# A change to a kernel

A Trainium2 kernel in raw Bass. Each change is traced through the code before it is run; then its result is given, and at the end why.

## The inputs

The reference program's inputs, by name, type and shape:

~~~text
x: float32 [32, 128, 256]
ctx_1024: float32 [32, 128, 256]
L0_xattn_igate_w: float32 [8, 768]
L0_xattn_igate_b: float32 [8]
L0_xattn_fgate_w: float32 [8, 768]
L0_xattn_fgate_b: float32 [8]
L0_xattn_out_w: float32 [256]
L0_ffn_gate_w: float32 [256, 8]
L0_ffn_w1: float32 [8, 256, 1024]
L0_ffn_b1: float32 [8, 1024]
L0_ffn_w2: float32 [8, 1024, 256]
L0_ffn_b2: float32 [8, 256]
~~~

## The kernel

This version passes the check below. Parts that the changes do not touch are left out, as marked.

~~~python
from contextlib import ExitStack
import concourse.bass as bass
from concourse import mybir
ALU = mybir.AluOpType
ACT = mybir.ActivationFunctionType
AX = mybir.AxisListType.X
F32 = mybir.dt.float32
F16 = mybir.dt.float16
BF16 = mybir.dt.bfloat16
I32 = mybir.dt.int32
P = 128
EPS = 1e-6
# ... lines 13 to 15 left out
class Chain:
    def __init__(self, sem, per_step):
        self.sem, self.per_step, self.base, self.n = sem, per_step, 0, 0
    def begin(self, step):
        self.base, self.n = step * self.per_step, 0
    def inc(self, ins):
        self.n += 1
        ins.then_inc(self.sem, 1)
    def wait(self, eng):
        eng.wait_ge(self.sem, self.base + self.n)
    def link(self, eng, ins):
        self.inc(ins)
        self.wait(eng)
    def end(self):
        assert self.n == self.per_step, (self.n, self.per_step)
def build(nc, x, ctx_in, igate_w, igate_b, fgate_w, fgate_b, out_w, gate_w, w1, b1, w2, b2, out):
    NB, S, D = x.shape
    NH = igate_b.shape[0]
    DH = D // NH
    HG = P // DH
    KC = D // P
    NE, _, F = w1.shape
    FC = F // P
    SB = 4
    NSTEP = NB // SB
    T = NB * S
    G = SB * NH
# ... lines 43 to 46 left out
    PAD_ROW = NE * T
    TABLE = NE * T + P
# ... lines 49 to 55 stand in the diff
    out_rows = out.rearrange("b s d -> (b s) d")
    xf_dram = nc.dram_tensor("xf_rows", (T, D), F32, kind="Internal").ap()
    xf_step = xf_dram.rearrange("(g j s) d -> g s j d", j=SB, s=S)
# ... lines 59 to 65 left out
    with ExitStack() as ctx:
        def sb(name, shape, dt=F32):
            return ctx.enter_context(nc.sbuf_tensor(name, shape, dt))
        def sem(name):
# ... lines 70 to 76 stand in the diff
        qkT = sb("q_and_k_transposed", [P, 2, SB, 2 * KC, P])
        E = sb("decay_slots", [P, SB, NH, P])
        Hs = sb("h_slots", [P, SB, NH, DH + 1])
        work = sb("work", [P, SB, D])
        stage = sb("weight_stage", [P, 2, PW])
        ident = sb("ident", [P, P])
# ... lines 83 to 89 stand in the diff
        wgr = E[:, 2, 0, 0:6 * KC * NH].rearrange("p (c o) -> p c o", c=3 * KC)
        graw = E[:, 3, 0, 0:2 * NH].rearrange("p (a h) -> p a h", a=2)
        b1raw = E[0:NE * FC, 1, 0, :]
        wg = sb("gate_w_sum", [P, 2 * KC, 2 * NH])
        gw = sb("router_w", [P, KC, NE])
        b1T = sb("b1_turned", [P, NE, FC])
# ... lines 96 to 110 stand in the diff
        lnv = sb("ln_var", [P, SB])
        rs = sb("rstd", [P, SB])
        nt1 = sb("newton", [P, SB])
        vsum = sb("v_sum", [P, SB, NH])
        gs = sb("gates", [P, SB, 2, NH])
        nabs = sb("minus_abs_f", [P, SB, NH])
        ex1 = sb("exp_f", [P, SB, NH])
        lsg = sb("log_sigmoid", [P, SB, NH])
        csb = sb("log_f_sum", [P, G])
        acol = sb("i_minus_sum", [P, 2, G])
        arun = sb("running_max", [G, P])
        mld = sb("max_log_d", [P, G])
        en = sb("exp_minus_max", [P, 2, SB, NH])
# ... lines 124 to 126 left out
        hv = sb("h_var", [P, G])
        hln = ssq
        ht = nabs[:, :, :].rearrange("p j h -> p (j h)")
        hy = sb("h_rstd", [P, G])
        m1 = sb("top1", [P, SB])
        kmax = sb("key_max", [P, SB])
        m2 = sb("top2", [P, SB])
        mask = sb("chosen", [P, SB, NE], BF16)
        p2 = sb("exp_top2", [P, SB])
# ... lines 136 to 150 left out
        ps_s = ctx.enter_context(nc.psum_tensor("scores", [P, HG, 512], F32))
        ps_h = ctx.enter_context(nc.psum_tensor("pv", [P, 512], F32))
        ps_m = ctx.enter_context(nc.psum_tensor("gate_bank", [P, 512], F32))
        ps_x = ctx.enter_context(nc.psum_tensor("route_bank", [P, 512], F32))
# ... lines 155 to 157 left out
        ps_aT = ps_m[0:G, 128:128 + P]
# ... lines 159 to 162 left out
        s_held = sem("held")
        s_const = sem("const_in")
        s_c0 = sem("zeroed")
        s_cp = sem("pool_consts")
        s_tab0 = sem("table_fill")
# ... lines 168 to 174 stand in the diff
        s_lo = sem("weights_low")
        c_dn = Chain(sem("dve_next"), DVE_NEXT)
# ... lines 177 to 182 stand in the diff
        s_vc = sem("v_ready")
        s_tq = sem("qk_turned")
# ... lines 185 to 192 left out
        s_run = sem("running_max_ready")
# ... lines 194 to 204 left out
        s_hve = sem("h_var_ready")
        s_hy = sem("h_rstd_guess")
        s_ve2 = sem("var2_ready")
        s_rs2 = sem("rstd2_guess")
        s_x1 = sem("x1_ready")
        s_xf = sem("xf_ready")
        s_xo = sem("x1_written")
        s_xfo = sem("xf_written")
        s_xt = sem("xf_turned")
        s_xe = sem("xf_turned_in_sbuf")
        s_lg = sem("logits_ready")
        s_m2 = sem("top2_ready")
        s_p2 = sem("exp_top2_ready")
        s_mk = sem("chosen_ready")
        s_rk = sem("rank_ready")
        s_rec = sem("records_ready")
        s_sc = sem("table_scattered")
# ... lines 222 to 236 stand in the diff
                for o, gate in ((0, igate_w), (NH, fgate_w)):
# ... lines 238 to 251 stand in the diff
                def weights(n_half, half):
                    src = (w1_dram, w2_dram)[half]
                    dst = stage[:, half, :]
                    if half:
                        dst = dst.rearrange("p (c d) -> p c d", d=D)
                    sp.dma_start(dst, src[n_half]).then_inc(s_w[half], 16)
# ... lines 258 to 306 stand in the diff
            def _(pool):
                pool.sem_inc(s_rf, 1)
                pool.sem_inc(s_xfo, 16)
                tab0 = stage[:, 0, 0:2 * TB].rearrange("p (n w) -> p n w", w=2)
                pool.iota(tab0[:, :, 0:1].bitcast(I32), [[0, TB]], base=T, channel_multiplier=0).then_inc(s_tab0, 1)
                pool.memset(tab0[:, :, 1:2], 0.0).then_inc(s_tab0, 1)
                pool.memset(ident[:, :], 0.0).then_inc(s_c0, 1)
# ... lines 314 to 323 left out
                pool.memset(low[:, :], -3e38).then_inc(s_cp, 1)
                for p in range(2):
                    pool.memset(vaug[:, p, :, :, DH:DH + 1], 1.0).then_inc(s_cp, 1)
                pool.iota(it_rev[:, :, :], [[0, SB], [-1, NE]], base=NE, channel_multiplier=0).then_inc(s_cp, 1)
                pool.iota(it_base[:, :], [[T, NE]], base=0, channel_multiplier=0).then_inc(s_cp, 1)
                pool.iota(it_tok[:, :], [[S, SB]], base=0, channel_multiplier=1).then_inc(s_cp, 1)
                pool.wait_ge(s_tab, 16)
                big = pool.to_reg(BIG)
                def masks(step):
                    g = number(step)
                    for j in range(SB):
                        pool.wait_ge(s_e[j], (g + 1) * 16)
                        pool.sem_inc(s_held, 1)
                        pool.affine_select(out=E[:, j, :, :], in_=E[:, j, :, :], compare_op=ALU.is_ge, fill=big,
# ... lines 338 to 347 stand in the diff
                        for k in range(2):
                            pool.indirect_dma_start(
                                table, bass.IndirectOffsetOnAxis(ap=sloti[:, j, k:k + 1], axis=0),
                                rec[:, j, k, :], None, bounds_check=TABLE - 1,
# ... lines 352 to 358 stand in the diff
                def rsqrt_guess(var, ln, y, chain, ready, done, count):
                    act.wait_ge(ready, count)
                    chain.link(act, act.activation(ln, var, ACT.Ln))
                    act.activation(y, ln, ACT.Exp, scale=-0.5).then_inc(done, 1)
                def next_guess(step):
                    c_an.begin(number(step))
                    rsqrt_guess(ve[:, :], lnv[:, :], rs[:, :], c_an, s_ve, s_rs, number(step) + 1)
                def turned(step, j):
                    g = number(step)
                    act.wait_ge(s_tq, g * SB + j + 1)
                    act.activation(qkT[:, step[1], j, :, :].rearrange("p c t -> p (c t)"), ps_t[:, :],
                                   ACT.Copy).then_inc(s_te, 1)
                def log_sigmoid(step):
                    g = number(step)
                    act.wait_ge(s_na, g + 1)
                    c_an.link(act, act.activation(ex1[:, :, :], nabs[:, :, :], ACT.Exp))
                    act.activation(lsg[:, :, :], ex1[:, :, :], ACT.Ln, bias=1.0).then_inc(s_ln, 1)
                    c_an.end()
                def exp_minus_max(step):
                    g = number(step)
                    act.wait_ge(s_mld, g + 1)
                    for j in range(SB):
                        ins = act.activation(
                            en[:, step[1], j, :].rearrange("p (u k) -> p k u", u=KC),
                            mld[:, j * NH:(j + 1) * NH].rearrange("p (k u) -> p k u", u=KC), ACT.Exp, scale=-1.0)
                    ins.then_inc(s_en, 1)
                def decay(step, j):
# ... lines 386 to 391 left out
                    ins.then_inc(s_ee, 1)
                def weights_high(step, n):
                    g, half, q = number(step), n % 2, n // 2
                    act.wait_ge(s_w[half], (g * 2 + (q + 1)) * 16)
                    if half == 0:
                        dst = w1s[:, bass.ds(g, 1), 0, q, :].rearrange("p a f -> p (a f)")
                    else:
                        dst = w2s[:, bass.ds(g, 1), 0, q * (FC // 2):(q + 1) * (FC // 2), :].rearrange(
                            "p a c d -> p (a c d)")
                    act.activation(dst, stage[:, half, :], ACT.Copy, scale=W_SCALE).then_inc(s_hi, 1)
                def h_out(step, j):
                    g = number(step)
                    act.wait_ge(s_pv, g * SB + j + 1)
                    h = ps_h[:, 0:NH * (DH + 1)].rearrange("p (h e) -> p h e", h=NH)
                    act.activation(Hs[:, j, :, :], h, ACT.Copy)
                    act.activation(work[:, j, :].rearrange("p (h e) -> p h e", h=NH), h[:, :, 0:DH],
                                   ACT.Square).then_inc(s_hev, 1)
                def prologue(step):
                    next_guess(step)
                    for j in range(SB):
                        turned(step, j)
                    log_sigmoid(step)
# ... lines 414 to 455 stand in the diff
                pe.wait_ge(s_const, 16 * (2 * HG + 5))
                for c in range(3 * KC):
                    ins = pe.transpose(ps_x[:, 16 * c:16 * c + 16], wraw[:, c * P:(c + 1) * P],
                                       ident[0:2 * NH, 0:2 * NH])
                ins = pe.transpose(ps_x[:, 256:256 + NE * FC], b1raw, ident[0:NE * FC, 0:NE * FC])
                ins.then_inc(s_wt, 1)
                def turn(step, j):
                    g = number(step)
                    pe.wait_ge(s_qn, g * SB + j + 1)
# ... lines 465 to 467 left out
                    for c in range(KC):
                        ins = pe.transpose(ps_t[:, (KC + c) * P:(KC + c + 1) * P],
                                           ctxb[:, j, c * P:(c + 1) * P], ident[:, :])
                    ins.then_inc(s_tq, 1)
                def gates(step, first):
                    g = number(step)
                    if not first:
                        pe.wait_ge(s_mld, g)
                    pe.wait_ge(s_cd, 1)
                    pe.wait_ge(s_te, g * SB + SB + 1)
                    for j in range(SB):
                        for c in range(2 * KC):
                            ins = pe.matmul(ps_m[:, j * 2 * NH:(j + 1) * 2 * NH], qkT[:, step[1], j, c, :], wg[:, c, :],
                                            start=(c == 0), stop=(c == 2 * KC - 1))
                    ins.then_inc(s_gt, 1)
                def log_f_sum(step):
                    g = number(step)
# ... lines 485 to 492 stand in the diff
                def scores(step, j):
                    g = number(step)
                    pe.wait_ge(s_cm, g * SB + j + 1)
                    for u in range(KC):
                        for k in range(HG):
                            r = slice(DH * k, DH * k + DH)
                            ins = pe.matmul(ps_s[:, k, u * P:(u + 1) * P], qkT[r, step[1], j, KC + u, :],
                                            qkT[r, step[1], j, u, :], start=True, stop=True)
                    ins.then_inc(s_s, 1)
                def times_v(step, j):
# ... lines 503 to 505 left out
                    for u in range(KC):
                        for k in range(HG):
                            h = u * HG + k
# ... lines 509 to 531 stand in the diff
                    for d in range(1, SB):
                        pe.matmul(ps_rank[:, d * NE:], ones[:, :], chosen[:, 0:(SB - d) * NE], start=False,
                                  stop=(d == SB - 1))
                    for j in range(SB):
                        ins = pe.matmul(ps_tot, ones[:, :], mask[:, j, :], start=(j == 0), stop=(j == SB - 1))
                    ins.then_inc(s_rk, 1)
                def prologue(step):
                    for j in range(SB):
# ... lines 540 to 567 stand in the diff
                    dve.sem_inc(s, n)
                dve.wait_ge(s_cp, 10)
                dve.wait_ge(s_wt, 1)
                c_cd = Chain(sem("dve_setup"), 0)
# ... lines 572 to 583 left out
                dve.sem_inc(s_cd, 1)
# ... lines 585 to 588 left out
                def stats(c, src, parts, mean_var, var_eps, ready):
                    for j in range(SB):
                        c.inc(dve.bn_stats(parts[:, j, :], src[:, j, :]))
                    c.wait(dve)
                    dve.sem_inc(s_held, 1)
                    for j in range(SB):
                        c.inc(dve.bn_aggr(mean_var[:, j, :], parts[:, j, :]))
                    c.wait(dve)
# ... lines 597 to 613 stand in the diff
                    vs = vsum[:, :, :].rearrange("p j h -> p (j h)")
                    c_dn.link(dve, dve.tensor_reduce(vs, ctx_h, AX, ALU.add))
# ... lines 616 to 622 stand in the diff
                    bias = gbias[:, :, :].rearrange("p a h -> p (a h)").unsqueeze(1).broadcast_to([P, SB, 2 * NH])
                    c_dn.link(dve, dve.tensor_tensor(gs[:, :, :, :].rearrange("p j a h -> p j (a h)"),
# ... lines 625 to 642 stand in the diff
                def weights_low(step, n):
                    g, half, q = number(step), n % 2, n // 2
# ... lines 645 to 653 left out
                def c_of(step, j):
                    g = number(step)
                    dve.wait_ge(s_s, g * SB + j + 1)
                    dve.wait_ge(s_ee, g * SB + j + 1)
                    c = E[:, j, :, :].rearrange("p (k u) s -> p k (u s)", u=KC)
                    dve.scalar_tensor_tensor(out=c, in0=ps_s[:, :, 0:KC * P], scalar=QK_SCALE, in1=c,
# ... lines 660 to 665 stand in the diff
                    c.inc(dve.tensor_reduce(ssq[:, :], sq, AX, ALU.add))
                    rows = Hs[:, :, :, DH]
# ... lines 668 to 676 left out
                    dve.tensor_scalar(hv[:, :], hv[:, :], LN_EPS, None, ALU.add).then_inc(s_hve, 1)
                    dve.wait_ge(s_hy, g + 1)
                    refine(c, hv[:, :], hy[:, :], ht[:, :])
                    c.link(dve, dve.tensor_tensor(hy[:, :], hy[:, :], rn[:, :], ALU.mult))
                    h = Hs[:, :, :, :].rearrange("p j h e -> p (j h) e")[:, :, 0:DH]
# ... lines 682 to 707 stand in the diff
                                                         in1=revidx[:, :, :], op0=ALU.is_equal, op1=ALU.mult))
                    c.link(dve, dve.tensor_reduce(kmax[:, :], key[:, :, :], AX, ALU.max))
                    c.link(dve, dve.tensor_tensor(oh1[:, :, :], key[:, :, :], wide(kmax[:, :]), ALU.is_equal))
                    c.link(dve, dve.scalar_tensor_tensor(out=dl2[:, :, :], in0=oh1[:, :, :], scalar=-BIG,
                                                         in1=dl[:, :, :], op0=ALU.mult, op1=ALU.add))
                    dve.tensor_reduce(m2[:, :], dl2[:, :, :], AX, ALU.max).then_inc(s_m2, 1)
                    dve.wait_ge(s_m2, g + 1)
                    c.link(dve, dve.tensor_tensor(key[:, :, :], dl2[:, :, :], wide(m2[:, :]), ALU.is_equal))
                    c.link(dve, dve.tensor_tensor(key[:, :, :], key[:, :, :], revidx[:, :, :], ALU.mult))
# ... lines 717 to 722 stand in the diff
                    c.link(dve, dve.tensor_scalar(den[:, :], p2[:, :], 1.0, None, ALU.add))
# ... lines 724 to 734 left out
                    for oh, t in ((oh1, tmp1), (oh2, tmp2)):
                        c.inc(dve.tensor_tensor(t[:, :, :], oh[:, :, :], rsum[:, :, :], ALU.mult))
                    c.wait(dve)
                    for k, t in enumerate((tmp1, tmp2)):
# ... lines 739 to 776 stand in the diff
            "p a (w c t) -> p a w c t", w=2, c=FC)
        xh = normed[:, 0:2, :].bitcast(F16).rearrange("p a (w c t) -> p a w c t", w=2, c=KC)
# ... lines 779 to 785 left out
        c_tl = Chain(sem("tile_list_steps"), 0)
# ... lines 787 to 818 left out
        with nc.Block() as block:
            @block.sync
            def _(sp):
                sp.dma_start(b2r, b2.partition_broadcast(P)).then_inc(s_b2, 16)
                sp.wait_ge(s_tl, 2)
                def ids(tr, ahead, dst, sems, wait=None):
                    row = sp.value_load(rowi[0:1, bass.ds(tr.t + ahead, 1)], min_val=0, max_val=PAD_ROW)
                    if wait is not None:
# ... lines 827 to 843 left out
            def _(pool):
                pool.sem_inc(s_af, FREE0)
# ... lines 846 to 848 left out
                def gather(tr, ahead):
                    k = tr.slot(ahead)
                    pool.wait_ge(s_ig[k], tr.landed(ahead))
                    pool.sem_inc(s_held, 1)
# ... lines 853 to 855 left out
                def add_rows(tr):
                    k = tr.slot(-1)
                    pool.wait_ge(s_y, tr.t + Y0)
                    pool.sem_inc(s_held, 1)
# ... lines 860 to 863 left out
                    pool.sem_inc(s_af, 1)
# ... lines 865 to 877 left out
            def _(pe):
                def turn_rows(tr, ahead):
# ... lines 880 to 883 left out
                    ins.then_inc(s_xT, 1)
                def layer1(tr, expert):
                    half = FC // 2
                    for f in range(FC):
# ... lines 888 to 893 left out
                        if f % half == half - 1:
                            ins.then_inc(s_l1, 1)
                def layer2(tr, expert):
# ... lines 897 to 904 left out
                    ins.then_inc(s_l2, 1)
                pe.sem_inc(s_l2, L20)
# ... lines 907 to 925 left out
            def _(act):
                act.sem_inc(s_ge, GE0)
                act.wait_ge(s_tl, 2)
                def turn(tr, first, left):
# ... lines 930 to 935 left out
                    for half in range(2):
# ... lines 937 to 941 left out
                        ins.then_inc(s_ge, 1)
# ... lines 943 to 1033 left out
~~~

## The check

Each version is built for the chip and then run in the instruction-level simulator with its race detector on. The run must end, and the outputs must be finite and agree with the reference within bounds. A version can fail by a data race, a semaphore race, a deadlock, NaN or inf, wrong values, a read of memory that it has not written, or a refusal by the build. The simulator fills memory that was never written with NaN and refuses most reads of bytes that still belong to an earlier tile. The race detector takes semaphore waits and drains, with what follows from them, as order. Queue order serves between TensorE's matmuls and transposes, except in the row-tile case below; on another engine it does not order a compute instruction's write after an earlier compute instruction's read, whatever the distance. It also counts as data races, when nothing orders them, two engines on one PSUM bank and 32-partition quadrant, reads included; two matmuls from different row tiles of one tiling mode into one bank and quadrant; and two Pool instructions in which different Q7 cores both read or both write the same 16 partitions, the cores being counted from each operand's start partition. A wait on an engine's compute instruction covers its earlier compute instructions. Most reads of SBUF or PSUM bytes last written under another tensor's name are refused, padding included.

## Change 1, to the kernel above

~~~diff
--- before.py
+++ after.py
@@ -49,7 +49,7 @@
     TB = TABLE // P
     LOOP_TURNS = (NT - 3) // 4
     assert 4 * LOOP_TURNS + 3 == NT
-    DVE_NEXT, DVE_HERE, ACT_NEXT, ACT_HERE = 14, 47, 2, 2
+    DVE_NEXT, DVE_HERE, DVE_LAST, ACT_NEXT, ACT_HERE, ACT_LAST = 14, 13, 34, 2, 1, 1
     xs_dram = x.rearrange("(g j) s d -> g s j d", j=SB)
     ctx_dram = ctx_in.rearrange("(g j) s d -> g s j d", j=SB)
     out_dram = out.rearrange("(g j) s d -> g s j d", j=SB)
@@ -70,7 +70,8 @@
             return ctx.enter_context(nc.semaphore(name))
         w1s = sb("w1_halves", [P, NE, 2, KC, F], F16)
         w2s = sb("w2_halves", [P, NE, 2, FC, D], F16)
-        xbuf = sb("x_slots", [P, 2, SB, D])
+        xin = sb("x_to_norm", [P, SB, D])
+        xres = sb("x_residual", [P, SB, D])
         ctxb = sb("ctx_slots", [P, SB, D])
         normed = sb("normed", [P, SB, D])
         vaug = sb("v_centred_and_one", [P, 2, SB, NH, DH + 1])
@@ -83,7 +84,7 @@
         tri = sb("tri", [P, P])
         tri_s = sb("tri_strict", [P, P], BF16)
         ones = sb("ones", [P, P], BF16)
-        low = sb("low", [G, P])
+        low = sb("low", [G, 1])
         outw = sb("out_w_rows", [P, D])
         gbias = sb("gate_bias_rows", [P, 2, NH])
         wraw = E[0:2 * NH, 0, :, :].rearrange("p a c -> p (a c)")[:, 0:3 * D]
@@ -96,15 +97,15 @@
         revidx = sb("rev_index", [P, SB, NE])
         ebase = sb("expert_base", [P, NE])
         tok = sb("token_ids", [P, SB])
-        h_flat = Hs[:, :, :, :].rearrange("p j h e -> p (j h e)")
-        dl, key, oh1, oh2, dl2, rsum, tmp1, tmp2 = (
-            h_flat[:, n * SB * NE:(n + 1) * SB * NE].rearrange("p (j e) -> p j e", j=SB) for n in range(8))
-        it_rev = dl.bitcast(I32)
-        it_base = h_flat[:, 64:64 + NE].bitcast(I32)
-        it_tok = h_flat[:, 96:96 + SB].bitcast(I32)
+        h_flat = sb("routing_work", [P, 5 * SB * NE])
+        dl, key, oh1, oh2, dl2 = (
+            h_flat[:, n * SB * NE:(n + 1) * SB * NE].rearrange("p (j e) -> p j e", j=SB) for n in range(5))
+        rsum, tmp1, tmp2 = dl, key, dl2
+        it_rev, it_base, it_tok = dl.bitcast(I32), key[:, 0, :].bitcast(I32), oh1[:, 0, 0:SB].bitcast(I32)
         v_flat = vaug[0:1, :, :, :, :].rearrange("p a j h e -> p (a j h e)")
         exf, pastf, rowf, jf, it_j, rowi, exi = (v_flat[:, n * NL:(n + 1) * NL] for n in range(7))
         it_j, rowi, exi = (a.bitcast(I32) for a in (it_j, rowi, exi))
+        xT = ctxb[:, :, :].rearrange("p j (c t) -> p j c t", c=KC)
         st = sb("bn_parts", [P, SB, 6])
         mv = sb("mean_var", [P, SB, 2])
         ve = sb("var_eps", [P, SB])
@@ -168,7 +169,8 @@
         s_tab = sem("table_written")
         s_wt = sem("gate_w_transposed")
         s_cd = sem("dve_consts")
-        s_x = [sem(f"x_in{p}") for p in range(2)]
+        s_x = sem("x_in")
+        s_xr = sem("x_residual_in")
         s_ctx = sem("ctx_in")
         s_w = [sem(f"weights_in{p}") for p in range(2)]
         s_hi = sem("weights_high")
@@ -177,6 +179,8 @@
         c_dh = Chain(sem("dve_here"), DVE_HERE)
         c_an = Chain(sem("act_next"), ACT_NEXT)
         c_ah = Chain(sem("act_here"), ACT_HERE)
+        c_dl = Chain(sem("dve_last"), DVE_LAST)
+        c_al = Chain(sem("act_last"), ACT_LAST)
         s_ve = sem("var_ready")
         s_rs = sem("rstd_guess")
         s_qn = sem("q_normed")
@@ -222,15 +226,14 @@
         s_rf = sem("records_free")
         def number(step):
             return step[0] * 2 + step[1]
-        def after(step):
-            return (step[0] + step[1], 1 - step[1])
-        def run_steps(eng, prologue, body):
+        def run_steps(eng, prologue, body, epilogue):
             prologue((0, 0))
+            body(None, (0, 0), (0, 1))
             with eng.Fori(0, NSTEP // 2 - 1) as i:
-                body((i, 0), True)
-                body((i, 1), True)
-            body((NSTEP // 2 - 1, 0), True)
-            body((NSTEP // 2 - 1, 1), False)
+                body((i, 0), (i, 1), (i + 1, 0))
+                body((i, 1), (i + 1, 0), (i + 1, 1))
+            body((NSTEP // 2 - 1, 0), (NSTEP // 2 - 1, 1), None)
+            epilogue((NSTEP // 2 - 1, 1))
         with nc.Block() as block:
             @block.sync
             def _(sp):
@@ -238,14 +241,15 @@
                     for r in range(HG):
                         sp.dma_start(wraw[o + KC * r:o + KC * r + KC, :], gate[r::HG, :]).then_inc(s_const, 16)
                 sp.dma_start(b1raw, b1.rearrange("e (c p) -> (e c) p", p=P)).then_inc(s_const, 16)
-                sp.dma_start(xbuf[:, 0, :, :], xs_dram[0]).then_inc(s_x[0], 16)
+                sp.dma_start(xin[:, :, :], xs_dram[0]).then_inc(s_x, 16)
                 sp.dma_start(ctxb[:, :, :], ctx_dram[0]).then_inc(s_ctx, 16)
-                sp.dma_start(xbuf[:, 1, :, :], xs_dram[1]).then_inc(s_x[1], 16)
+                sp.dma_start(xres[:, :, :], xs_dram[0]).then_inc(s_xr, 16)
                 sp.dma_start(gw[:, :, :], gate_w.rearrange("(k p) e -> p k e", p=P)).then_inc(s_const, 16)
                 sp.dma_start(outw[:, :], out_w.partition_broadcast(P)).then_inc(s_const, 16)
                 for a, gate in ((0, igate_b), (1, fgate_b)):
                     sp.dma_start(graw[:, a, :], gate.partition_broadcast(P)).then_inc(s_const, 16)
                 sp.wait_ge(s_tab0, 2)
+                sp.sem_inc(s_held, 1)
                 sp.dma_start(table.rearrange("(p n) w -> p n w", p=P),
                              stage[:, 0, 0:2 * TB].bitcast(I32).rearrange("p (n w) -> p n w", w=2)).then_inc(s_tab, 16)
                 sp.wait_ge(s_tab, 16)
@@ -258,49 +262,76 @@
                 def scans(step, free):
                     g = number(step)
                     sp.wait_ge(s_run, g + 1)
+                    sp.sem_inc(s_held, 1)
                     sp.dma_start(scan_dram[g], arun[:, :]).then_inc(s_scan, 16)
                     sp.wait_ge(s_scan, (g + 1) * 16)
                     for j in range(SB):
                         if free:
                             sp.wait_ge(s_pv, g * SB + (j + 1 - SB))
+                        sp.sem_inc(s_held, 1)
                         sp.dma_start(E[:, j, :, :],
                                      scan_dram[g, j * NH:j * NH + NH, :].partition_broadcast(P)).then_inc(s_e[j], 16)
-                def prologue(step):
-                    weights(0, 0)
-                    weights(0, 1)
-                    scans(step, False)
-                def body(step, more):
+                def load_x(step):
+                    g = number(step)
+                    sp.wait_ge(s_qn, g * SB)
+                    sp.sem_inc(s_held, 1)
+                    sp.dma_start(xin[:, :, :], xs_dram[g]).then_inc(s_x, 16)
+                def load_ctx(step, first):
+                    g = number(step)
+                    sp.wait_ge(s_tq, g * SB)
+                    sp.wait_ge(s_vc, g)
+                    if not first:
+                        sp.wait_ge(s_lg, g - 1)
+                    sp.sem_inc(s_held, 1)
+                    sp.dma_start(ctxb[:, :, :], ctx_dram[g]).then_inc(s_ctx, 16)
+                def write_xf(step):
+                    g = number(step)
+                    sp.wait_ge(s_xf, (g + 1) * SB)
+                    sp.sem_inc(s_held, 1)
+                    sp.dma_start(xf_step[g], normed[:, :, :]).then_inc(s_xfo, 16)
+                def write_x1(step):
+                    g = number(step)
+                    sp.wait_ge(s_x1, g + 1)
+                    sp.sem_inc(s_held, 1)
+                    sp.dma_start(out_dram[g], xres[:, :, :]).then_inc(s_xo, 16)
+                def early(last, step, nxt):
                     g = number(step)
                     for half in range(2):
                         sp.wait_ge(s_lo, g * SB + half + 1)
+                        sp.sem_inc(s_held, 1)
                         weights(g * 2 + 1, half)
-                    if more:
-                        scans(after(step), True)
+                    if nxt is not None:
+                        scans(nxt, True)
+                    if last is not None:
+                        write_xf(last)
+                        sp.wait_ge(s_xo, g * 16)
+                        sp.sem_inc(s_held, 1)
+                        sp.dma_start(xres[:, :, :], xs_dram[g]).then_inc(s_xr, 16)
+                    if nxt is not None:
                         for half in range(2):
                             sp.wait_ge(s_lo, g * SB + half + 3)
+                            sp.sem_inc(s_held, 1)
                             weights(g * 2 + 2, half)
-                    sp.wait_ge(s_x1, g + 1)
-                    sp.dma_start(out_dram[g], xbuf[:, step[1], :, :]).then_inc(s_xo, 16)
-                    sp.wait_ge(s_xf, (g + 1) * SB)
-                    sp.dma_start(xf_step[g], normed[:, :, :]).then_inc(s_xfo, 16)
-                    sp.wait_ge(s_xo, (g + 1) * 16)
-                def body_and_loads(step, more, last_load):
-                    body(step, more)
-                    if last_load:
-                        g = number(step)
-                        sp.dma_start(xbuf[:, step[1], :, :], xs_dram[g + 2]).then_inc(s_x[step[1]], 16)
-                        sp.wait_ge(s_tq, g * SB + 2 * SB)
-                        sp.wait_ge(s_vc, g + 2)
-                        sp.dma_start(ctxb[:, :, :], ctx_dram[g + 2]).then_inc(s_ctx, 16)
-                prologue((0, 0))
-                sp.wait_ge(s_tq, SB)
-                sp.wait_ge(s_vc, 1)
-                sp.dma_start(ctxb[:, :, :], ctx_dram[1]).then_inc(s_ctx, 16)
-                with sp.Fori(0, NSTEP // 2 - 1) as i:
-                    body_and_loads((i, 0), True, True)
-                    body_and_loads((i, 1), True, True)
-                body_and_loads((NSTEP // 2 - 1, 0), True, False)
-                body_and_loads((NSTEP // 2 - 1, 1), False, False)
+                def late(step, after_next):
+                    load_x(after_next)
+                    load_ctx(after_next, False)
+                    write_x1(step)
+                end = NSTEP // 2 - 1
+                weights(0, 0)
+                weights(0, 1)
+                load_x((0, 1))
+                scans((0, 0), False)
+                load_ctx((0, 1), True)
+                early(None, (0, 0), (0, 1))
+                with sp.Fori(0, end) as i:
+                    late((i, 0), (i + 1, 0))
+                    early((i, 0), (i, 1), (i + 1, 0))
+                    late((i, 1), (i + 1, 1))
+                    early((i, 1), (i + 1, 0), (i + 1, 1))
+                write_x1((end, 0))
+                early((end, 0), (end, 1), None)
+                write_x1((end, 1))
+                write_xf((end, 1))
                 sp.wait_ge(s_xo, 16 * NSTEP)
                 sp.wait_ge(s_xfo, 16 * (NSTEP + 1))
             @block.gpsimd
@@ -338,10 +369,8 @@
                                            base=0, pattern=[[0, NH], [1, P]], channel_multiplier=-1).then_inc(s_em, 1)
                 def prologue(step):
                     masks(step)
-                def body(step, more):
-                    g = number(step)
-                    if more:
-                        masks(after(step))
+                def scatter(step):
+                    g = number(step)
                     pool.wait_ge(s_rec, g + 1)
                     pool.sem_inc(s_held, 1)
                     for j in range(SB):
@@ -352,7 +381,12 @@
                                 oob_is_err=False).then_inc(s_sc, 16)
                     pool.wait_ge(s_sc, (g + 1) * (2 * SB * 16))
                     pool.sem_inc(s_rf, 1)
-                run_steps(pool, prologue, body)
+                def body(last, step, nxt):
+                    if nxt is not None:
+                        masks(nxt)
+                    if last is not None:
+                        scatter(last)
+                run_steps(pool, prologue, body, scatter)
             @block.scalar
             def _(act):
                 act.preload_act_table_set("natural_log_exp_and_others")
@@ -414,42 +448,62 @@
                     exp_minus_max(step)
                     for j in range(SB):
                         decay(step, j)
-                def body(step, more):
-                    g = number(step)
-                    c_ah.begin(g)
-                    if more:
-                        nxt = after(step)
-                        next_guess(nxt)
+                def h_guess(step):
+                    c_ah.begin(number(step))
+                    rsqrt_guess(hv[:, :], hln[:, :], hy[:, :], c_ah, s_hve, s_hy, number(step) + 1)
+                    c_ah.end()
+                def x1_guess(step):
+                    c_al.begin(number(step))
+                    rsqrt_guess(ve[:, :], lnv[:, :], rs[:, :], c_al, s_ve2, s_rs2, number(step) + 1)
+                    c_al.end()
+                def xf_turned(step, r):
+                    g = number(step)
+                    act.wait_ge(s_xt, g * (SB // 2) + r + 1)
+                    act.activation(xT[:, 2 * r:2 * r + 2, :, :].rearrange("p j c t -> p (j c t)"), ps_x[:, :],
+                                   ACT.Copy).then_inc(s_xe, 1)
+                def second_gate(step):
+                    act.wait_ge(s_m2, number(step) + 1)
+                    act.activation(p2[:, :], m2[:, :], ACT.Exp).then_inc(s_p2, 1)
+                def body(last, step, nxt):
                     weights_high(step, 0)
                     h_out(step, 0)
-                    if more:
-                        turned(nxt, 0)
-                        turned(nxt, 1)
+                    if nxt is not None:
+                        next_guess(nxt)
+                    h_out(step, 1)
+                    if nxt is not None:
+                        for j in range(SB):
+                            turned(nxt, j)
                     weights_high(step, 1)
-                    h_out(step, 1)
-                    if more:
-                        turned(nxt, 2)
-                        turned(nxt, 3)
+                    h_out(step, 2)
+                    if nxt is not None:
+                        log_sigmoid(nxt)
                     weights_high(step, 2)
-                    h_out(step, 2)
-                    if more:
-                        log_sigmoid(nxt)
                     h_out(step, 3)
+                    if last is not None:
+                        x1_guess(last)
+                    if nxt is not None:
+                        exp_minus_max(nxt)
                     weights_high(step, 3)
-                    if more:
-                        exp_minus_max(nxt)
+                    h_guess(step)
+                    if nxt is not None:
                         decay(nxt, 0)
+                    if last is not None:
+                        xf_turned(last, 0)
+                    if nxt is not None:
                         decay(nxt, 1)
-                    rsqrt_guess(hv[:, :], hln[:, :], hy[:, :], c_ah, s_hve, s_hy, g + 1)
-                    if more:
+                    if last is not None:
+                        xf_turned(last, 1)
+                    if nxt is not None:
                         decay(nxt, 2)
-                    rsqrt_guess(ve[:, :], lnv[:, :], rs[:, :], c_ah, s_ve2, s_rs2, g + 1)
-                    if more:
                         decay(nxt, 3)
-                    act.wait_ge(s_m2, g + 1)
-                    act.activation(p2[:, :], m2[:, :], ACT.Exp).then_inc(s_p2, 1)
-                    c_ah.end()
-                run_steps(act, prologue, body)
+                    if last is not None:
+                        second_gate(last)
+                def epilogue(step):
+                    x1_guess(step)
+                    xf_turned(step, 0)
+                    xf_turned(step, 1)
+                    second_gate(step)
+                run_steps(act, prologue, body, epilogue)
             @block.tensor
             def _(pe):
                 pe.wait_ge(s_cp, 10)
@@ -485,8 +539,12 @@
                     pe.wait_ge(s_ls, g + 1)
                     pe.matmul(ps_cs, tri[:, :], lsg[:, :, :].rearrange("p j h -> p (j h)"),
                               start=True, stop=True).then_inc(s_cs, 1)
+                def turn_a(step):
+                    g = number(step)
                     pe.wait_ge(s_a, g + 1)
                     pe.transpose(ps_aT, acol[:, step[1], :], ident[:, :]).then_inc(s_aT, 1)
+                def turn_max(step):
+                    g = number(step)
                     pe.wait_ge(s_run, g + 1)
                     pe.sem_inc(s_held, 1)
                     pe.transpose(ps_ab, arun[:, :], ident[0:G, 0:G]).then_inc(s_ab, 1)
@@ -509,23 +567,25 @@
                             ins = pe.matmul(ps_h[:, h * (DH + 1):(h + 1) * (DH + 1)], E[:, j, k * KC + u, :],
                                             vaug[:, step[1], j, h, :], start=True, stop=True)
                     ins.then_inc(s_pv, 1)
-                def route(step):
-                    g = number(step)
-                    pe.wait_ge(s_xf, (g + 1) * SB)
-                    for r in range(SB // 2):
-                        pe.wait_ge(s_xe, g * (SB // 2) + r + 1)
-                        for j in range(2):
-                            for c in range(KC):
-                                ins = pe.transpose(ps_x[:, (j * KC + c) * P:(j * KC + c + 1) * P],
-                                                   normed[:, 2 * r + j, c * P:(c + 1) * P], ident[:, :])
-                        ins.then_inc(s_xt, 1)
+                def turn_xf(step, r):
+                    g = number(step)
+                    pe.wait_ge(s_xf, g * SB + 2 * r + 2)
+                    pe.wait_ge(s_xe, g * (SB // 2) + r + 1)
+                    for j in range(2):
+                        for c in range(KC):
+                            ins = pe.transpose(ps_x[:, (j * KC + c) * P:(j * KC + c + 1) * P],
+                                               normed[:, 2 * r + j, c * P:(c + 1) * P], ident[:, :])
+                    ins.then_inc(s_xt, 1)
+                def logits(step):
+                    g = number(step)
                     pe.wait_ge(s_xe, g * (SB // 2) + SB // 2 + 1)
-                    xT = work[:, :, :].rearrange("p j (c t) -> p j c t", c=KC)
                     for j in range(SB):
                         for c in range(KC):
                             ins = pe.matmul(ps_log[:, j, :], xT[:, j, c, :], gw[:, c, :],
                                             start=(c == 0), stop=(c == KC - 1))
                     ins.then_inc(s_lg, 1)
+                def ranks(step):
+                    g = number(step)
                     pe.wait_ge(s_mk, g + 1)
                     chosen = mask[:, :, :].rearrange("p j e -> p (j e)")
                     pe.matmul(ps_rank, tri_s[:, :], chosen, start=True, stop=False)
@@ -540,28 +600,42 @@
                         turn(step, j)
                     gates(step, True)
                     log_f_sum(step)
-                def body(step, more):
-                    nxt = after(step)
+                    turn_a(step)
+                    turn_max(step)
+                def body(last, step, nxt):
                     scores(step, 0)
                     scores(step, 1)
                     times_v(step, 0)
-                    if more:
+                    if nxt is not None:
                         turn(nxt, 0)
                         turn(nxt, 1)
                     scores(step, 2)
                     times_v(step, 1)
-                    if more:
+                    if nxt is not None:
                         turn(nxt, 2)
                         turn(nxt, 3)
                     scores(step, 3)
+                    if nxt is not None:
+                        gates(nxt, False)
                     times_v(step, 2)
-                    if more:
-                        gates(nxt, False)
+                    if nxt is not None:
+                        log_f_sum(nxt)
                     times_v(step, 3)
-                    if more:
-                        log_f_sum(nxt)
-                    route(step)
-                run_steps(pe, prologue, body)
+                    if nxt is not None:
+                        turn_a(nxt)
+                        turn_max(nxt)
+                    if last is not None:
+                        turn_xf(last, 0)
+                        turn_xf(last, 1)
+                        logits(last)
+                        ranks(last)
+                def epilogue(step):
+                    turn_xf(step, 0)
+                    turn_xf(step, 1)
+                    logits(step)
+                    ranks(step)
+                pe.sem_inc(s_lg, 1)
+                run_steps(pe, prologue, body, epilogue)
             @block.vector
             def _(dve):
                 for s, n in ((s_te, 1), (s_cm, 1), (s_hev, 1), (s_xe, 1)):
@@ -597,17 +671,17 @@
                     dve.tensor_scalar(var_eps[:, :], mean_var[:, :, 1], LN_EPS, None, ALU.add).then_inc(ready, 1)
                 def next_stats(step):
                     c_dn.begin(number(step))
-                    dve.wait_ge(s_x[step[1]], (step[0] + 1) * 16)
-                    stats(c_dn, xbuf[:, step[1], :, :], st, mv, ve, s_ve)
+                    dve.wait_ge(s_x, (number(step) + 1) * 16)
+                    stats(c_dn, xin[:, :, :], st, mv, ve, s_ve)
                 def next_norm(step, first):
                     g = number(step)
                     dve.wait_ge(s_rs, g + 1)
                     refine(c_dn, ve[:, :], rs[:, :], nt1[:, :])
                     if not first:
-                        dve.wait_ge(s_xfo, g * 16)
+                        dve.wait_ge(s_xfo, (g - 1) * 16)
                     dve.wait_ge(s_ctx, (g + 1) * 16)
                     for j in range(SB):
-                        dve.tensor_scalar(normed[:, j, :], xbuf[:, step[1], j, :], mv[:, j, 0:1], rs[:, j:j + 1],
+                        dve.tensor_scalar(normed[:, j, :], xin[:, j, :], mv[:, j, 0:1], rs[:, j:j + 1],
                                           ALU.subtract, ALU.mult).then_inc(s_qn, 1)
                 def centre_v(step):
                     ctx_h = ctxb[:, :, :].rearrange("p j (h e) -> p (j h) e", h=NH)
@@ -616,7 +690,7 @@
                     v = vaug[:, step[1], :, :, :].rearrange("p j h e -> p (j h) e")[:, :, 0:DH]
                     dve.scalar_tensor_tensor(out=v, in0=vs.unsqueeze(2).broadcast_to([P, G, DH]), scalar=-1.0 / DH,
                                              in1=ctx_h, op0=ALU.mult, op1=ALU.add).then_inc(s_vc, 1)
-                def next_gates(step, first):
+                def gate_bias(step):
                     g = number(step)
                     f = gs[:, :, 1, :]
                     dve.wait_ge(s_gt, g + 1)
@@ -625,18 +699,27 @@
                                                      ps_gate.rearrange("p j a h -> p j (a h)"), bias, ALU.add))
                     dve.scalar_tensor_tensor(out=nabs[:, :, :], in0=f, scalar=-1.0, in1=f, op0=ALU.mult,
                                              op1=ALU.min).then_inc(s_na, 1)
+                def log_f(step):
+                    g = number(step)
+                    f = gs[:, :, 1, :]
                     dve.wait_ge(s_ln, g + 1)
                     dve.scalar_tensor_tensor(out=lsg[:, :, :], in0=f, scalar=0.0, in1=lsg[:, :, :], op0=ALU.min,
                                              op1=ALU.subtract).then_inc(s_ls, 1)
+                def next_a(step):
+                    g = number(step)
                     dve.wait_ge(s_cs, g + 1)
                     c_dn.inc(dve.tensor_copy(csb[:, :], ps_cs))
                     dve.tensor_tensor(acol[:, step[1], :].rearrange("p (j h) -> p j h", j=SB), gs[:, :, 0, :],
                                       ps_cs.rearrange("p (j h) -> p j h", j=SB), ALU.subtract).then_inc(s_a, 1)
+                def running_max(step, first):
+                    g = number(step)
                     dve.wait_ge(s_aT, g + 1)
                     if not first:
                         dve.wait_ge(s_scan, g * 16)
                         dve.wait_ge(s_en, g)
-                    dve.tensor_tensor_scan(arun[:, :], ps_aT, low[:, :], -3e38, ALU.max, ALU.max).then_inc(s_run, 1)
+                    dve.tensor_tensor_scan(arun[:, :], ps_aT, low[:, :].broadcast_to([G, P]), -3e38, ALU.max, ALU.max).then_inc(s_run, 1)
+                def max_log_decay(step):
+                    g = number(step)
                     dve.wait_ge(s_ab, g + 1)
                     c_dn.wait(dve)
                     dve.tensor_tensor(mld[:, :], csb[:, :], ps_ab, ALU.add).then_inc(s_mld, 1)
@@ -660,6 +743,7 @@
                                              op0=ALU.mult, op1=ALU.mult).then_inc(s_cm, 1)
                 def h_norm(step):
                     g, c = number(step), c_dh
+                    c.begin(g)
                     dve.wait_ge(s_hev, g * SB + SB + 1)
                     dve.wait_ge(s_en, g + 1)
                     sq = work[:, :, :].rearrange("p j (h e) -> p (j h) e", h=NH)
@@ -682,26 +766,29 @@
                     c.link(dve, dve.tensor_tensor(sq, h, hy[:, :].unsqueeze(2).broadcast_to([P, G, DH]), ALU.mult))
                     c.link(dve, dve.tensor_tensor(work[:, :, :], work[:, :, :],
                                                   outw[:, :].unsqueeze(1).broadcast_to([P, SB, D]), ALU.mult))
-                    xs = xbuf[:, step[1], :, :]
+                    dve.wait_ge(s_xr, (g + 1) * 16)
+                    xs = xres[:, :, :]
                     dve.tensor_tensor(xs, xs, work[:, :, :], ALU.add).then_inc(s_x1, 1)
+                    c.end()
+                def x1_stats(step):
+                    g, c = number(step), c_dl
+                    c.begin(g)
                     dve.wait_ge(s_x1, g + 1)
-                def x1_norm(step):
-                    g, c = number(step), c_dh
-                    stats(c, xbuf[:, step[1], :, :], st, mv, ve, s_ve2)
+                    stats(c, xres[:, :, :], st, mv, ve, s_ve2)
+                def x1_norm(step, last):
+                    g, c = number(step), c_dl
                     dve.wait_ge(s_rs2, g + 1)
+                    if not last:
+                        dve.wait_ge(s_tq, (g + 3) * SB)
                     refine(c, ve[:, :], rs[:, :], nt1[:, :])
                     for j in range(SB):
-                        dve.tensor_scalar(normed[:, j, :], xbuf[:, step[1], j, :], mv[:, j, 0:1],
+                        dve.tensor_scalar(normed[:, j, :], xres[:, j, :], mv[:, j, 0:1],
                                           rs[:, j:j + 1], ALU.subtract, ALU.mult).then_inc(s_xf, 1)
                 def wide(ap):
                     return ap.unsqueeze(2).broadcast_to([P, SB, NE])
-                def route(step):
-                    g, c = number(step), c_dh
-                    for r in range(SB // 2):
-                        dve.wait_ge(s_xt, g * (SB // 2) + r + 1)
-                        dve.tensor_copy(work[:, 2 * r:2 * r + 2, :].rearrange("p j d -> p (j d)"),
-                                        ps_x[:, :]).then_inc(s_xe, 1)
-                    dve.wait_ge(s_lg, g + 1)
+                def choose(step):
+                    g, c = number(step), c_dl
+                    dve.wait_ge(s_lg, g + 2)
                     c.link(dve, dve.tensor_reduce(m1[:, :], ps_log, AX, ALU.max))
                     c.link(dve, dve.tensor_tensor(dl[:, :, :], ps_log, wide(m1[:, :]), ALU.subtract))
                     c.link(dve, dve.scalar_tensor_tensor(out=key[:, :, :], in0=dl[:, :, :], scalar=0.0,
@@ -717,6 +804,8 @@
                     c.link(dve, dve.tensor_reduce(kmax[:, :], key[:, :, :], AX, ALU.max))
                     c.link(dve, dve.tensor_tensor(oh2[:, :, :], key[:, :, :], wide(kmax[:, :]), ALU.is_equal))
                     dve.tensor_tensor(mask[:, :, :], oh1[:, :, :], oh2[:, :, :], ALU.add).then_inc(s_mk, 1)
+                def records(step):
+                    g, c = number(step), c_dl
                     dve.wait_ge(s_rf, g + 1)
                     recf = rec[:, :, :, :].bitcast(F32)
                     dve.wait_ge(s_p2, g + 1)
@@ -739,38 +828,57 @@
                         c.inc(dve.tensor_reduce(slotf[:, :, k], t[:, :, :], AX, ALU.add))
                     c.wait(dve)
                     dve.tensor_copy(sloti[:, :, :], slotf[:, :, :]).then_inc(s_rec, 1)
+                    c.end()
                 def prologue(step):
                     next_stats(step)
                     next_norm(step, True)
+                    gate_bias(step)
+                    log_f(step)
+                    next_a(step)
+                    running_max(step, True)
+                    max_log_decay(step)
                     centre_v(step)
-                    next_gates(step, True)
                     c_dn.end()
-                def body(step, more):
-                    nxt = after(step)
-                    c_dh.begin(number(step))
-                    if more:
+                def body(last, step, nxt):
+                    c_of(step, 0)
+                    if nxt is not None:
                         next_stats(nxt)
-                    c_of(step, 0)
-                    if more:
+                    c_of(step, 1)
+                    if nxt is not None:
                         next_norm(nxt, False)
                     weights_low(step, 0)
-                    c_of(step, 1)
-                    if more:
+                    c_of(step, 2)
+                    if nxt is not None:
                         centre_v(nxt)
                     weights_low(step, 1)
-                    c_of(step, 2)
+                    c_of(step, 3)
+                    if nxt is not None:
+                        gate_bias(nxt)
                     weights_low(step, 2)
-                    c_of(step, 3)
-                    if more:
-                        next_gates(nxt, False)
+                    if nxt is not None:
+                        log_f(nxt)
+                        next_a(nxt)
+                        running_max(nxt, False)
+                    if last is not None:
+                        x1_stats(last)
+                    if nxt is not None:
+                        max_log_decay(nxt)
                         c_dn.end()
+                    if last is not None:
+                        x1_norm(last, nxt is None)
                     weights_low(step, 3)
                     h_norm(step)
-                    x1_norm(step)
-                    route(step)
-                    c_dh.end()
-                run_steps(dve, prologue, body)
-        b2r = xbuf[:, :, :, :].rearrange("p a j d -> p (a j) d")
+                    if last is not None:
+                        choose(last)
+                        records(last)
+                def epilogue(step):
+                    x1_stats(step)
+                    x1_norm(step, True)
+                    choose(step)
+                    records(step)
+                run_steps(dve, prologue, body, epilogue)
+        b2r = qkT[:, 0, :, :, :].rearrange("p j c t -> p (j c t)").rearrange(
+            "p (e d) -> p e d", e=NE)
         xg = ctxb
         hf = E[:, 0:2, :, :].rearrange("p a c t -> p a (c t)")
         hh = E[:, 2:4, :, :].rearrange("p a c t -> p a (c t)").bitcast(F16).rearrange(
~~~

### Trace

1. Hunks in order.
- Constants: DVE_HERE 47 becomes 13 plus DVE_LAST 34; ACT_HERE 2 becomes 1 plus ACT_LAST 1.
- Buffers: `xbuf` becomes `xin` and `xres`; `low` shrinks to [G, 1]; `h_flat` leaves `Hs` for its own `routing_work`; `xT` becomes a view of `ctxb`.
- Semaphores: `s_x` list becomes `s_x` and `s_xr`; chains `c_dl`, `c_al` added.
- `run_steps`: bodies take (last, step, nxt), with an epilogue; routing runs one step late.
- SP: loads, stores and scans are reordered into `early` and `late`.
- Pool: scatter is for `last`.
- ACT: body reordered, `xf_turned` added on `ps_x`.
- PE: `route` split into `turn_xf`, `logits`, `ranks`; `pe.sem_inc(s_lg, 1)` added.
- DVE: `next_gates` and `route` split; xT copy removed; waits on `s_tq`, `s_xr`, `s_lg` added.
- Second part: `b2r` moves to parity 0 of `qkT`.

2. Constants and sizes. `ps_x[:, :]` is 512 wide and holds 2*KC*128, so KC = 2 and D = 256. `xin` plus `xres` take 8 KiB per partition, as `xbuf` did. `routing_work` adds 5*SB*NE words and `low` loses most of 512 bytes, so growth is small. DVE_NEXT = 14 gives 8 (stats) + refine + centre_v + gate_bias + next_a, so refine counts 3. `c_dl` shows 8 + 3 + 10 in `choose` and 5 in `records`, or 26, leaving 8 for lines 724 to 734. `h_norm` shows 7, leaving 6 for lines 668 to 676. Those lines are left out, but 13 + 34 = 47 agrees with the old total. Each ACT chain has one link, matching 1 and 1.

3. `low[:, :].broadcast_to([G, P])` feeds the scan from a column that Pool fills by `pool.memset(low[:, :], -3e38).then_inc(s_cp, 1)`, and DVE has waited on `s_cp` at 10. `it_rev`, `it_base`, `it_tok` now lie in separate slots of `routing_work`, written by Pool iotas under that name before the same wait. `b2r` needs 8 x 256 words if it fills the former `xbuf` space, and one parity of `qkT` is 4*4*128 = 2048 words; the second block starts after the first ends.

4. Does a load of `ctxb` overwrite xT still in use? `load_ctx` for g waits `s_lg` at g - 1. With the initial increment, `logits(h)` leaves `s_lg` at h + 2, so g - 1 means logits of step g - 3, the last user in that body. For g = 2 the initial 1 suffices, and no xT exists yet. The reads of ctx g - 1 are covered by `s_tq` at 4g and `s_vc` at g.

5. Can ACT write xT while ctx is still read? `xf_turned` waits `s_xt`, which PE raises after `turn(nxt, ...)`, and PE waited on `s_xf`, which DVE raises in `x1_norm(last)` after `centre_v(nxt)`. Both readers are therefore earlier on engines whose later instructions are waited on. Closed.

6. `normed` now alternates between q of `nxt` and xf of `last`. `next_norm` waits `s_xfo` at (g - 1)*16. The initial increment is 16 and each step's write adds 16, so this means xf of g - 3 is written; that is the preceding occupant. `x1_norm(last)` with number g waits `s_tq` at (g + 3)*4, meaning turns of step g + 2, which is `nxt`. Closed.

7. Queue order across PE and ACT is the next place, since ACT's `turned` moved. The new ACT body begins:
`weights_high(step, 0)`, `h_out(step, 0)`, `next_guess(nxt)`, `h_out(step, 1)`, then `for j in range(SB): turned(nxt, j)`.
The PE body is: scores 0, scores 1, `times_v(step, 0)`, `turn(nxt, 0)`, `turn(nxt, 1)`, scores 2, `times_v(step, 1)`, `turn(nxt, 2)`, `turn(nxt, 3)`.
Is `turn(nxt, 1)` able to run before `turned(nxt, 0)`?

8. `ps_t` has no slot index. `turned` copies the whole `ps_t[:, :]` into `qkT[:, step[1], j, :, :]`, which is 2*KC*128 = 512 floats, one 2 KiB bank. `turn` fills columns up to (2*KC)*P = 512 of the same bank for each j. So turn 1 overwrites exactly what turned 0 must read, and needs `turned(nxt, 0)` first.

9. How is that held? Lines 465 to 467, left out between the `s_qn` wait and the ctx transposes, should hold it. The printed lines point to its value: `dve.sem_inc` gives `s_te` an initial 1, one credit for one free bank, and `gates` waits `s_te` at g*SB + SB + 1 for four copies of step g. A free-bank wait for turn j is then g*SB + j + 1. It is not printed, so both cases are followed.

10. With that wait, first body: step (0, 0), nxt (0, 1), g = 1. After the prologue `s_te` is 1 + 4 = 5.
- PE `turn(nxt, 0)` needs 5 and runs, raising `s_tq` to 5.
- PE `turn(nxt, 1)` needs 6, which only `turned((0, 1), 0)` gives.
- ACT has finished `h_out(step, 0)` (`s_pv` at 1) and `next_guess`, and stands at `h_out(step, 1)`, whose line is `act.wait_ge(s_pv, g * SB + j + 1)` with g = 0, j = 1, so `s_pv` at 2.
- `s_pv` gets its second increment from `times_v(step, 1)`, which is behind `turn(nxt, 1)` on PE.
PE waits for ACT and ACT waits for PE. The Trainium skill lets TensorE's queue pull only weight loads ahead of matmuls, with matmuls in program order, and states that ScalarE is strict FIFO, so neither side can pass its wait.

11. Could something else lift either semaphore? `s_te` has only the initial increment and `turned`; `s_pv` is raised in `times_v` alone among the printed lines. In the version before, ACT ran `turned(nxt, 0)` and `turned(nxt, 1)` between h_out 0 and h_out 1, which fed PE's turn 1 in time. The diff moved those calls behind `h_out(step, 1)` but left PE's two turns before `times_v(step, 1)`. Nothing in the new order compensates.

12. Without such a wait, PE would overwrite `ps_t` before ACT copied it, a race; yet the passing order and the credit of 1 make the wait much the likelier. DVE and SP come earlier or independently: `next_norm` supplies `s_qn` after `c_of(step, 1)`, whose scores are already issued.

13. Does anything fail before this cycle? The prologue's DMA order (`load_x`, scans, `load_ctx`) is guarded by `s_qn` at 4, `s_run` at 1, `s_tq` at 4 and `s_vc` at 1, all raised in the prologue. No earlier race or refusal shows.

14. Weighing: the cycle in the first body holds on every schedule, with the wait on `s_te` inferred from its credit and the single bank. A race on `ps_t` is the lesser possibility; a chain count off in unseen lines would be a build refusal but the totals agree. Forecast: the run stops, PE at the second turn of step 1 and ACT at the second `h_out` of step 0.

Verdict before the run: it deadlocks (chance of passing: 4 in 100).

### Result

The version deadlocked.

~~~text
DeadlockException: Deadlock detected!
simulate(): machine quiescent with 52 timeline(s) still parked — deadlock:
  core 0 I-1186: parked on SemWait { wait: SyncWait { sync_type: semaphore, id: 126, ant_name: Some("qk_in_sbuf"), wait_mode: sem_ge_imm, wait_value: Some(6), wait_reg: None }, receive_overhead_ns: 29 }
  core 0 I-1901: parked on SemWait { wait: SyncWait { sync_type: semaphore, id: 145, ant_name: Some("scores_ready"), wait_mode: sem_ge_imm, wait_value: Some(3), wait_reg: None }, receive_overhead_ns: 11 }
  core 0 I-415: parked on SemWait { wait: SyncWait { sync_type: semaphore, id: 139, ant_name: Some("running_max_in0"), wait_mode: sem_ge_imm, wait_value: Some(32), wait_reg: None }, receive_overhead_ns: 8 }
[cut]
~~~

## Trying a fix

Step 10 found this: `qk_in_sbuf` at 6 is PE's `turn(nxt, 1)`; `scores_ready` at 3 is DVE's `c_of(step, 2)`, stranded behind it; `running_max_in0` at 32 is Pool's `masks(nxt)`. The list is cut. ACT must free `ps_t` before `h_out(step, 1)`.

~~~diff
--- before.py
+++ after.py
@@ -470,8 +470,10 @@
                     if nxt is not None:
                         next_guess(nxt)
+                        turned(nxt, 0)
+                        turned(nxt, 1)
                     h_out(step, 1)
                     if nxt is not None:
-                        for j in range(SB):
-                            turned(nxt, j)
+                        turned(nxt, 2)
+                        turned(nxt, 3)
                     weights_high(step, 1)
                     h_out(step, 2)
~~~

ACT now copies turns 0 and 1 before it waits for `times_v(step, 1)`, so PE gets 6 and then 7 on `s_te`. Turns 2 and 3 stand behind that product on both engines. The chain counts and memory totals stay the same. The remaining risk is a race or cycle in the delayed routing, which no run has reached; the printed waits around `normed`, `ctxb`, `xres` and `ps_x` appear to close it. Chance of passing: 84 in 100.

The patched version passed the check.

The run confirms that the cycle is gone and that the routing one step late, which the first run never reached, passes; the patched version was not run on a chip. It cures the fault and gives up only the grouping of the four copies. The printed order shows that "ACT must free `ps_t` before `h_out(step, 1)`" is too strong: PE's first two turns could instead follow `times_v(step, 1)`. Copy 0 alone before `h_out(step, 1)` would also break the cycle.

## Why change 1 failed

The rule is that a wait may not stand ahead of the work its own producer waits for. It comes from the code's waits: `ps_t` has one credit, so PE's second turn needs ACT's first copy. Before the change, ACT made two copies between `h_out(step, 0)` and `h_out(step, 1)`, which kept PE moving to `times_v(step, 1)`. The Trainium skill's TensorE page keeps matmuls in program order and ScalarE strict FIFO, so a chip would hang too (not run).

The trace in hindsight. Step 10 decided it, after steps 7 and 8 named the order and the single bank, and these hold. Step 1 lists DVE's wait on `s_lg` as added, but it was there before and only its value changed, from g + 1 to g + 2. Step 9 inferred the wait in `turn` from left-out lines; the message's `wait_value: Some(6)` bears it out, and so speaks against the race that step 12 allowed. Step 2 inferred the chain shares of `refine` and of the left-out lines; the patched version keeps those constants and passed.

To carry over. When calls that free a shared buffer are moved past a wait on one engine, count the buffer's free credits and check that the producer of that wait is not queued behind a use of the buffer that needs one of the moved calls. Uses that the remaining credits and the copies still ahead of the wait cover may stand in front of it, as PE's first two turns do in the patched version.
